# A change to a kernel

A Trainium2 kernel in raw Bass. Each change is traced through the code before it is run; then its result is given, and at the end why.

## The inputs

The reference program's inputs, by name, type and shape:

~~~text
L0_attn_x: float32 [8, 512, 128]
L0_attn_ln0_g: float32 [128]
L0_attn_ln0_b: float32 [128]
L0_attn_ln1_g: float32 [128]
L0_attn_ln1_b: float32 [128]
L0_attn_time_decay: float32 [128]
L0_attn_time_first: float32 [128]
L0_attn_tm_k: float32 [128]
L0_attn_tm_v: float32 [128]
L0_attn_tm_r: float32 [128]
L0_attn_Wk: float32 [128, 128]
L0_attn_Wv: float32 [128, 128]
L0_attn_Wr: float32 [128, 128]
L0_attn_Wo: float32 [128, 128]
L0_attn_cm_k: float32 [128]
L0_attn_cm_r: float32 [128]
L0_attn_Wck: float32 [128, 512]
L0_attn_Wcv: float32 [512, 128]
L0_attn_Wcr: float32 [128, 128]
L0_ffn_ln1_g: float32 [128]
L0_ffn_ln1_b: float32 [128]
L0_ffn_ln2_g: float32 [128]
L0_ffn_ln2_b: float32 [128]
L0_ffn_Wq: float32 [128, 128]
L0_ffn_Wk: float32 [128, 128]
L0_ffn_Wv: float32 [128, 128]
L0_ffn_Wo: float32 [128, 128]
L0_ffn_Wg: float32 [128, 8]
L0_ffn_W1: float32 [8, 128, 512]
L0_ffn_b1: float32 [8, 512]
L0_ffn_W2: float32 [8, 512, 128]
L0_ffn_b2: float32 [8, 128]
~~~

## The kernel

This version passes the check below. Parts that the changes do not touch are left out, as marked.

~~~python
from contextlib import ExitStack
import concourse.bass as bass
from concourse import mybir
F32 = mybir.dt.float32
F32R = mybir.dt.float32r
U32 = mybir.dt.uint32
ALU = mybir.AluOpType
ACT = mybir.ActivationFunctionType
AX_X = mybir.AxisListType.X
P = 128
EPS = 1e-5
VEC = ["L0_attn_ln0_g", "L0_attn_ln0_b", "L0_attn_ln1_g", "L0_attn_ln1_b", "L0_attn_time_decay",
# ... lines 13 to 16 left out
class Signal:
    def __init__(self, handle, per, start):
        self.sem, self.per, self.start = handle, per, start
    def at(self, b, k):
        return b * self.per + (k + self.start)
    def due(self, b, k):
        return not isinstance(b, int) or self.at(b, k) > self.start
class Chain:
    def __init__(self, engine, handle, per):
        self.engine, self.sem, self.per = engine, handle, per
    def begin(self, b, k=0):
        self.b, self.k = b, k
# ... lines 29 to 36 left out
    def end(self):
        assert self.k == self.per, (self.sem, self.k, self.per)
def build(nc, t, out):
    x = t["L0_attn_x"]
    B, T, C = x.shape
    NT = T // P
    F = t["L0_attn_Wck"].shape[1]
    NF = F // P
    E = t["L0_ffn_Wg"].shape[1]
    H, DH = 16, C // 16
    G = 4
    NG = H // G
    HW = P // G
    RS = 3 * DH
# ... lines 51 to 54 left out
    with ExitStack() as ctx:
# ... lines 56 to 59 left out
        def sig(name, per=1, start=0):
            return Signal(ctx.enter_context(nc.semaphore(name)), per, start)
# ... lines 62 to 86 left out
        ZA = sb("ZA", [P, NT, C])
# ... lines 88 to 92 left out
        K = sb("K", [P, T])
        V = sb("V", [P, T])
        R = sb("R", [P, T])
# ... lines 96 to 106 left out
        KK = EE
        RT = Z0
        X1 = sb("X1", [P, NT, C])
        Z1 = sb("Z1", [P, NT, C])
        HT = sb("HT", [P, T])
        QA = sb("QA", [P, NT, H, HW])
        KA = sb("KA", [P, NT, H, HW])
        VA = sb("VA", [P, NT, H, HW])
# ... lines 115 to 117 left out
        mvA = sb("mvA", [P, NT, 2])
        rsA = sb("rsA", [P, 4, NT])
# ... lines 120 to 124 left out
        PT = sb("PT", [P, 2 * G, T])
        CT = sb("CT", [P, T])
# ... lines 127 to 131 left out
        XZ = sb("XZ", [P, NT, C])
        RES = sb("RES", [P, NT, C])
        ZM = sb("ZM", [P, NT, C])
        MT = sb("MT", [P, T])
# ... lines 136 to 143 left out
        PR = sb("PR", [P, NT, E])
# ... lines 145 to 151 left out
        WT = sb("WT", [P, NT, E])
        WTT = CXT[0:E, :]
        psA = bank("psA", [P, T])
# ... lines 155 to 157 left out
        psX = bank("psX", [P, T])
# ... lines 159 to 162 left out
        s_w2 = sem("s_w2")
        s_ident = sem("s_ident")
        s_const = sem("s_const")
        s_colT = sem("s_colT")
        s_cols = sem("s_cols")
# ... lines 168 to 175 stand in the diff
            late, at = turns_late(name), USES.index(name)
            if not isinstance(b, int):
                before = use(3, name) - 3 * len(USES)
                return b * len(USES) + before
            own = b + late
            return sum(0 <= n - turns_late(u) < B and (n < own or i < at)
                       for n in range(-1, own + 1) for i, u in enumerate(USES))
        a_full = sem("a_full")
# ... lines 184 to 192 left out
        a_rstd = sig("a_rstd", 2)
# ... lines 194 to 206 left out
        z1_ready = sig("z1_ready")
        hi_ready = sig("hi_ready", 2)
        hi_copied = sig("hi_copied", 2)
# ... lines 210 to 214 left out
        m_ready = sig("m_ready", NG)
        v_full = sig("v_full", NG * NT)
        c_full = sig("c_full", NG)
        ct_ready = sig("ct_ready", NG)
        cx_ready = sig("cx_ready", NG)
        kept = sig("kept")
        X_CTX, X_OUT, X_ROWS, X_LOGITS, X_GATE, X_BIAS = range(6)
        x_full = sig("x_full", 6)
# ... lines 223 to 239 stand in the diff
        ml_ready = sig("ml_ready")
        ex_ready = sig("ex_ready")
        wt_ready = sig("wt_ready")
        out_done = sig("out_done", 16, start=16)
        dve_h, dve_a, dve_c = sem("dve_h"), sem("dve_a"), sem("dve_c")
# ... lines 245 to 248 left out
        def heads(ap):
            return ap.rearrange("p (c h d) -> p c h d", h=H, d=DH)
        def tokens(ap):
            return ap.rearrange("p (c n) -> p c n", c=NT)
        def apart(engine):
            i = int(engine is nc.gpsimd)
            idle_turn[i] = (idle_turn[i] + 1) % 16
            unread = idle[:, i, idle_turn[i]:idle_turn[i] + 1]
            if engine is nc.gpsimd:
# ... lines 258 to 265 stand in the diff
                turn(n, n + 1, n - 1, n - 2)
# ... lines 267 to 274 stand in the diff
                    for step in table.get(s, ()):
                        step(b)
        block = ctx.enter_context(nc.Block())
        @block.sync
        def _(sp):
            for i, n in enumerate(VEC):
                sp.dma_start(rows[i:i + 1, :], t[n].rearrange("(a n) -> a n", a=1)).then_inc(s_vec, 16)
            sp.dma_start(rows[NV:NV + E * NF, :],
                         t["L0_ffn_b1"].rearrange("e (c p) -> (e c) p", p=P)).then_inc(s_vec, 16)
            def load(b):
                if x_used.due(b, 0):
                    sp.wait_ge(x_used.sem, x_used.at(b, 0))
                sp.dma_start(X[:, :, :], x[b].rearrange("(c p) n -> p c n", p=P)).then_inc(x_in.sem, 16)
            def store(b):
# ... lines 289 to 294 stand in the diff
            sp.dma_start(wck[:, :], t["L0_attn_Wck"]).then_inc(s_sq, 16)
            sp.dma_start(wcv[:, :, :], t["L0_attn_Wcv"].rearrange("(c p) n -> p c n", p=P)).then_inc(s_sq, 16)
            sp.dma_start(wg[:, :], t["L0_ffn_Wg"]).then_inc(s_sq, 16)
            sp.dma_start(b2[:, :], t["L0_ffn_b2"]).then_inc(s_sq, 16)
            sp.dma_start(w1, t["L0_ffn_W1"].rearrange("e p f -> p e f")).then_inc(s_w1, 16)
            sp.dma_start(w2[:, :, :, :], t["L0_ffn_W2"].rearrange("e (c p) n -> p e c n", p=P)).then_inc(s_w2, 16)
            load(1)
            load(2)
            with sp.Fori(2, B - 1) as n:
# ... lines 304 to 307 left out
            sp.wait_ge(out_done.sem, out_done.at(B - 1, 16))
        N_VEC, N_SQ, N_CONST = 16 * (NV + 1), 16 * (len(SQUARE) + 4), 10 + E
        @block.gpsimd
        def _(pool):
# ... lines 312 to 329 left out
            own_a = Chain(pool, pool_a, 8)
            own_c = Chain(pool, pool_c, 1)
            def rstd(own, mv, rs, both):
                var = mv[:, :, 1]
                own.link(pool.tensor_scalar(rs[:, 1, :], var, EPS, None, ALU.add))
                last = pool.tensor_tensor(rs[:, 0, :], rs[:, 1, :], half[:, :], ALU.pow)
# ... lines 336 to 354 left out
            def head_shift(b):
                shift(b, "ZA").then_inc(hd_ready.sem, 1)
            def head_sigmoid(b):
                pool.wait_ge(a_taken, use(b, "R") + 1)
                apart(pool)
                pool.tensor_scalar(R[:, :], R[:, :], 0.5, 0.5, ALU.mult, ALU.add).then_inc(r_ready.sem, 1)
            def side(b):
                pool.wait_ge(exps_ready.sem, exps_ready.at(b, 1))
                pool.tensor_tensor(N2[:, :], EE[:, 3, :], V[:, :], ALU.mult).then_inc(n2_ready.sem, 1)
            def wkv_out(b):
                own_a.begin(b)
                pool.wait_ge(bb_ready.sem, bb_ready.at(b, 1))
                own_a.link(pool.tensor_tensor(D1[:, :], EE[:, 2, :], BB[:, 0:T], ALU.mult))
                pool.tensor_tensor(D1[:, :], D1[:, :], EE[:, 3, :], ALU.add).then_inc(d1_ready.sem, 1)
            def residual(b):
                pool.wait_ge(za_ready.sem, za_ready.at(b, 1))
                pool.tensor_tensor(Y1[:, :, :], Y1[:, :, :], X[:, :, :], ALU.add).then_inc(y1x_ready.sem, 1)
            def sigmoid(b):
                pool.wait_ge(a_taken, use(b, "rr") + 1)
# ... lines 374 to 379 stand in the diff
            def tail_shift(b):
                shift(b, "xc").then_inc(d_ready.sem, 1)
            def square(b):
                for f in range(NF):
# ... lines 384 to 405 stand in the diff
                own_c.begin(b)
                pool.wait_ge(c_stats.sem, c_stats.at(b, 1))
                apart(pool)
                rstd(own_c, mvC, rsC, False).then_inc(c_rstd.sem, 1)
                own_c.end()
            def c_split(b):
# ... lines 412 to 425 stand in the diff
            act.wait_ge(s_colT, 1)
            act.activation(cols[:, :], psA[:, 0:NV + E * NF], ACT.Copy).then_inc(s_cols, 1)
            act.wait_ge(s_cols, 1)
            act.activation(wdec[:, :], col["L0_attn_time_decay"], ACT.Exp).then_inc(s_dec, 1)
            act.wait_ge(s_const, N_CONST)
            act.activation(idle_act[:, :], half[:, 0:1], ACT.Copy).then_inc(h_taken.sem, 1)
            def affine(dst, src, g, c):
                return act.activation(dst, src, ACT.Identity, bias=col[c], scale=col[g])
            def head_rows(b):
                act.wait_ge(a_full, use(b, "ZA") + 1)
                affine(XA[:, 1:T + 1], psA[:, :], "L0_attn_ln0_g", "L0_attn_ln0_b").then_inc(a_taken, 1)
            def head_k(b):
                act.wait_ge(a_full, use(b, "K") + 1)
                act.activation(K[:, :], psA[:, :], ACT.Copy).then_inc(a_taken, 1)
            def head_v(b):
                act.wait_ge(a_full, use(b, "V") + 1)
                act.activation(V[:, :], psA[:, :], ACT.Copy).then_inc(a_taken, 1)
            def head_r(b):
                act.wait_ge(a_full, use(b, "R") + 1)
                act.activation(R[:, :], psA[:, :], ACT.Tanh, scale=0.5).then_inc(a_taken, 1)
            def wkv_exps(b):
                act.wait_ge(args_ready.sem, args_ready.at(b, 1))
                act.activation(EE[:, :, :], EE[:, :, :], ACT.Exp).then_inc(exps_ready.sem, 1)
            def rows_1(b):
                act.wait_ge(a_full, use(b, "xc") + 1)
                affine(XA[:, 1:T + 1], psA[:, :], "L0_attn_ln1_g", "L0_attn_ln1_b").then_inc(a_taken, 1)
            def relu(f):
                def step(b):
                    act.wait_ge(a_full, use(b, f"kk{f}") + 1)
                    act.activation(KK[:, f, :], psA[:, :], ACT.Relu).then_inc(a_taken, 1)
                return step
            def receptance(b):
                act.wait_ge(a_full, use(b, "rr") + 1)
                act.activation(RT[:, :, :], tokens(psA[:, :]), ACT.Tanh, scale=0.5).then_inc(a_taken, 1)
# ... lines 460 to 465 stand in the diff
                    act.activation(KT[:, g, :], psA[:, :], ACT.Copy).then_inc(a_taken, 1)
                return step
            def take_qt(g):
                def step(b):
                    act.wait_ge(a_full, use(b, f"qt{g}") + 1)
                    act.activation(Q1[:, g, :], psA[:, :], ACT.Copy).then_inc(a_taken, 1)
                return step
            def take_v(b):
                if v_full.due(b, 0):
                    act.wait_ge(v_full.sem, v_full.at(b, 0))
                act.wait_ge(a_full, use(b, "v") + 1)
                act.activation(VA[:, :, :, 0:DH], heads(psA[:, :]), ACT.Copy).then_inc(a_taken, 1)
            def q2(b, g):
                act.wait_ge(a_full, use(b, f"q2_{g}") + 1)
                act.activation(Q2[:, g % 2, :], psA[:, :], ACT.Copy).then_inc(a_taken, 1)
# ... lines 481 to 487 left out
            def c_ctx(b):
                act.wait_ge(x_full.sem, x_full.at(b, X_CTX + 1))
                act.activation(CXT[:, :], psX[:, :], ACT.Copy).then_inc(x_taken.sem, 1)
            def c_norm(b):
                act.wait_ge(x_full.sem, x_full.at(b, X_ROWS + 1))
                affine(MH[:, :], psX[:, :], "L0_ffn_ln2_g", "L0_ffn_ln2_b")
                affine(MT[:, :], psX[:, :], "L0_ffn_ln2_g", "L0_ffn_ln2_b").then_inc(x_taken.sem, 1)
            def c_gate(b):
                act.wait_ge(x_taken.sem, x_taken.at(b, X_LOGITS + 1))
                act.activation(EX[:, :, :], EX[:, :, :], ACT.Exp).then_inc(ex_ready.sem, 1)
            def c_gate_t(b):
# ... lines 499 to 516 stand in the diff
                        if k < NT and core is not None:
                            exps(core, g, k, 2 * i)
                            exps(core, g, k, 2 * i + 1)
                        if k >= NT and post is not None:
                            gelu(post, 2 * g + (k - NT) // 2, (k - NT) % 2 * 2 + i)
                        if k == 5 and i == 0:
# ... lines 523 to 530 stand in the diff
            pe.wait_ge(s_ident, 2)
            pe.wait_ge(s_vec, N_VEC)
            pe.transpose(psA[:, 0:NV + E * NF], rows[:, :], ident[0:NV + E * NF, 0:NV + E * NF]).then_inc(s_colT, 1)
            pe.wait_ge(s_cols, 1)
            pe.wait_ge(s_const, N_CONST)
            pe.wait_ge(s_sq, N_SQ)
            def transposes(dst, src):
                for c in range(NT):
                    last = pe.transpose(chunk(dst, c), src[:, c, :], ident[:, :])
                return last
            def to_tokens(dst, src, w):
                for c in range(NT):
                    last = pe.matmul(chunk(dst, c), chunk(src, c), w, start=True, stop=True)
                return last
            def head_rows(b):
                pe.wait_ge(zh_ready.sem, zh_ready.at(b, 1))
                if not isinstance(b, int) or b > 0:
                    pe.wait_ge(a_taken, use(b, "ZA"))
                transposes(psA, ZA).then_inc(a_full, 1)
            def head_k(b):
                pe.wait_ge(hmix_ready.sem, hmix_ready.at(b, 1))
                pe.wait_ge(a_taken, use(b, "K"))
                pe.matmul(psA[:, :], sq["L0_attn_Wk"][:, :], MK[:, :], start=True, stop=True).then_inc(a_full, 1)
            def head_v(b):
                pe.wait_ge(hmix_ready.sem, hmix_ready.at(b, 2))
                pe.wait_ge(a_taken, use(b, "V"))
# ... lines 557 to 561 left out
            def time_mix_out(b):
# ... lines 563 to 565 left out
            def rows_1(b):
# ... lines 567 to 569 left out
            def channel_mix_in(f):
                def step(b):
                    if f == 0:
                        pe.wait_ge(mix_ready.sem, mix_ready.at(b, 1))
                    pe.wait_ge(a_taken, use(b, f"kk{f}"))
                    pe.matmul(psA[:, :], chunk(wck, f), MK[:, :], start=True, stop=True).then_inc(a_full, 1)
                return step
            def receptance(b):
# ... lines 578 to 580 left out
            def channel_mix_out():
                for c in range(NT):
                    for f in range(NF):
                        last = pe.matmul(chunk(psA, c), chunk(KK[:, f, :], c), wcv[:, f, :],
                                         start=(f == 0), stop=(f == NF - 1))
                return last
            def channel_mix(b):
# ... lines 588 to 590 left out
            def rows_2(b):
# ... lines 592 to 594 left out
            def project_k(b):
# ... lines 596 to 598 left out
            def project_q(b):
                pe.wait_ge(a_taken, use(b, "q"))
                to_tokens(psA, HT, sq["L0_ffn_Wq"][:, :]).then_inc(a_full, 1)
            def project_v(b):
                pe.wait_ge(a_taken, use(b, "v"))
                to_tokens(psA, HT, sq["L0_ffn_Wv"][:, :]).then_inc(a_full, 1)
            def turn_k(g):
                def step(b):
                    pe.wait_ge(hi_copied.sem, hi_copied.at(b, 1))
                    pe.wait_ge(a_taken, use(b, f"kt{g}"))
                    transposes(psA, KA[:, :, g * G:(g + 1) * G, :].rearrange("p c h w -> p c (h w)")).then_inc(a_full, 1)
                return step
            def turn_q(g):
                def step(b):
                    pe.wait_ge(hi_copied.sem, hi_copied.at(b, 2))
                    pe.wait_ge(a_taken, use(b, f"qt{g}"))
                    transposes(psA, QA[:, :, g * G:(g + 1) * G, :].rearrange("p c h w -> p c (h w)")).then_inc(a_full, 1)
                return step
# ... lines 617 to 641 left out
            def times_v(b, g, c):
# ... lines 643 to 646 left out
                for j in range(G):
                    r = slice(j * HW, (j + 1) * HW)
                    last = pe.matmul(psV[r, :], VA[:, c, g * G + j, :], PT[:, (c % 2) * G + j, :],
                                     start=(c == 0), stop=(c == NT - 1))
                last.then_inc(v_full.sem, 1)
            def context(b, g):
                pe.wait_ge(ct_ready.sem, ct_ready.at(b, g + 1))
                for c in range(NT):
                    last = pe.transpose(chunk(psV, c), chunk(CT, c), ident[:, :])
                last.then_inc(c_full.sem, 1)
            def c_ctx(b):
                pe.wait_ge(cx_ready.sem, cx_ready.at(b, NG))
                if x_taken.due(b, X_CTX):
                    pe.wait_ge(x_taken.sem, x_taken.at(b, X_CTX))
                transposes(psX, CX[:, :, :, :].rearrange("p c h d -> p c (h d)")).then_inc(x_full.sem, 1)
            def c_out(b):
                pe.wait_ge(x_taken.sem, x_taken.at(b, X_OUT))
                to_tokens(psX, CXT, sq["L0_ffn_Wo"][:, :]).then_inc(x_full.sem, 1)
            def c_norm(b):
# ... lines 666 to 668 left out
            def c_logits(b):
                pe.wait_ge(x_taken.sem, x_taken.at(b, X_LOGITS))
                for c in range(NT):
                    last = pe.matmul(psX[:, c * E:(c + 1) * E], chunk(MT, c), wg[:, :], start=True, stop=True)
                last.then_inc(x_full.sem, 1)
            def c_gate(b):
                pe.wait_ge(wt_ready.sem, wt_ready.at(b, 1))
                pe.wait_ge(x_taken.sem, x_taken.at(b, X_GATE))
                for c in range(NT):
                    last = pe.transpose(chunk(psX[0:E, :], c), WT[:, c, :], ident[:, :])
                last.then_inc(x_full.sem, 1)
            def c_bias(b):
                pe.wait_ge(x_taken.sem, x_taken.at(b, X_BIAS))
                to_tokens(psX, WTT, b2[:, :]).then_inc(x_full.sem, 1)
            def hidden(b, core, e, f):
# ... lines 684 to 686 left out
                if n % (2 * NF) == 0 and core is not None:
                    pe.wait_ge(t_taken.sem, t_taken.at(core, (n // (2 * NF) + 1) * NT * G))
# ... lines 689 to 697 left out
            def expert(b, e, c, f):
                if c == 0 and f == 0:
                    pe.wait_ge(s_w2, 16)
                    pe.wait_ge(h_taken.sem, h_taken.at(b, (e + 1) * NF))
                    pe.wait_ge(y_taken.sem, y_taken.at(b, e))
                last = pe.matmul(chunk(psY, c), chunk(H1[:, e % 2, f, :], c), w2[:, e, f, :],
                                 start=(f == 0), stop=(f == NF - 1))
# ... lines 705 to 741 stand in the diff
                        if k == NT and core is not None:
                            times_v(core, g, NT - 1)
                        if k == 5 and nxt is not None:
# ... lines 745 to 769 stand in the diff
            own_h = Chain(dve, dve_h, 3)
            own_a = Chain(dve, dve_a, 8)
            own_m = Chain(dve, dve_m, NG)
            own_x = Chain(dve, dve_x, NG)
            own_c = Chain(dve, dve_c, 13)
            dve.wait_ge(s_dec, 1)
            dve.tensor_scalar(wdec[:, :], wdec[:, :], -1.0, None, ALU.mult).then_inc(s_wrow, 1)
            dve.memset(wrow[:, :], 0.0).then_inc(s_wrow, 1)
            dve.wait_ge(s_wrow, 2)
            dve.tensor_scalar(wrow[:, :], wrow[:, :], wdec[:, 0:1], None, ALU.add).then_inc(s_wrow, 1)
            dve.wait_ge(s_wrow, 3)
            dve.wait_ge(s_const, N_CONST)
            dve.tensor_copy(idle_dve[:, :], half[:, 0:1]).then_inc(y_taken.sem, 1)
            def split_w1():
# ... lines 784 to 786 left out
                dve.tensor_tensor(w1l[:, :, :], w1, w1h[:, :, :].bitcast(F32), ALU.subtract).then_inc(s_w1s, 1)
            def stats(own, src, st, mv):
                for c in range(NT):
                    last = dve.bn_stats(st[:, c, :], src[:, c, :])
# ... lines 791 to 793 left out
                for c in range(NT):
                    last = dve.bn_aggr(mv[:, c, :], st[:, c, :])
                return last
            def normed(dst, src, mv, rs):
                for c in range(NT):
                    last = dve.tensor_scalar(dst[:, c, :], src[:, c, :], mv[:, c, 0:1], rs[:, c:c + 1],
                                             ALU.subtract, ALU.mult)
                return last
# ... lines 802 to 808 left out
            def head_norm(b):
                dve.wait_ge(h_rstd.sem, h_rstd.at(b, 1))
                normed(ZA, X, mvH, rsH[:, 3, :]).then_inc(zh_ready.sem, 1)
# ... lines 812 to 816 left out
            def wkv_args(b):
                dve.wait_ge(a_taken, use(b, "K") + 1)
# ... lines 819 to 821 left out
                dve.tensor_tensor(EE[:, 1, :], K[:, :], PP[:, 1:T + 1], ALU.subtract)
                own_h.link(dve.scalar_tensor_tensor(out=DD[:, :], in0=K[:, :], scalar=col["L0_attn_time_first"],
                                                    in1=PP[:, 0:T], op0=ALU.add, op1=ALU.subtract))
                dve.tensor_scalar(EE[:, 2, :], DD[:, :], 0.0, -1.0, ALU.max, ALU.mult)
                dve.tensor_scalar(EE[:, 3, :], DD[:, :], 0.0, None, ALU.min).then_inc(args_ready.sem, 1)
                own_h.end()
            def wkv_scans(b):
                own_a.begin(b)
                dve.wait_ge(exps_ready.sem, exps_ready.at(b, 1))
                dve.wait_ge(a_taken, use(b, "V") + 1)
                dve.tensor_tensor_scan(BB[:, 1:T + 1], EE[:, 0, :], EE[:, 1, :], 0.0, ALU.mult, ALU.add).then_inc(bb_ready.sem, 1)
# ... lines 833 to 838 stand in the diff
                dve.wait_ge(r_ready.sem, r_ready.at(b, 1))
                own_a.link(dve.tensor_tensor(N1[:, :], N1[:, :], R[:, :], ALU.mult))
                dve.wait_ge(d1_ready.sem, d1_ready.at(b, 1))
# ... lines 842 to 847 stand in the diff
                stats(own_a, Y1, stA, mvA).then_inc(a_stats.sem, 1)
            def norm_1(b):
                dve.wait_ge(a_rstd.sem, a_rstd.at(b, 1))
                normed(ZA, Y1, mvA, rsA[:, 0, :]).then_inc(za_ready.sem, 1)
            def mixes(b):
                dve.wait_ge(d_ready.sem, d_ready.at(b, 1))
# ... lines 854 to 859 stand in the diff
                dve.wait_ge(y1x_ready.sem, y1x_ready.at(b, 1))
                dve.wait_ge(a_taken, use(b, "kv") + 1)
                if kept.due(b, 0):
                    dve.wait_ge(kept.sem, kept.at(b, 0))
                dve.tensor_tensor(X1[:, :, :], RT[:, :, :], Y1[:, :, :], ALU.add).then_inc(x_used.sem, 1)
                dve.wait_ge(x_used.sem, x_used.at(b, 1))
                stats(own_a, X1, stA, mvA).then_inc(a_stats.sem, 1)
                own_a.end()
# ... lines 868 to 883 stand in the diff
            def maximum(b, g, u):
                c, j = divmod(u, G)
                n = g * NT * G + u
                dve.wait_ge(s_full.sem, s_full.at(b, n + 1))
                dve.tensor_reduce(NM[:, c, g * G + j:g * G + j + 1], psS[:, n % 2, :], AX_X, ALU.max,
                                  negate=True).then_inc(s_taken.sem, 1)
            def maxima_beside_q(b, g):
                own_m.begin(b, g)
                dve.wait_ge(s_taken.sem, s_taken.at(b, (g + 1) * NT * G))
                hs = slice(g * G, (g + 1) * G)
                own_m.link(dve.tensor_copy(QA[:, :, hs, RS].bitcast(F32R), NM[:, :, hs]))
                dve.tensor_tensor(QA[:, :, hs, RS + 1], NM[:, :, hs], QA[:, :, hs, RS],
                                  ALU.subtract).then_inc(m_ready.sem, 1)
# ... lines 897 to 899 left out
            def context(b, g):
# ... lines 901 to 907 left out
                dve.tensor_tensor(CX[:, :, g * G:(g + 1) * G, :], ctx4[:, :, :, 0:DH],
                                  RD[:, :, :].unsqueeze(3).to_broadcast([P, NT, G, DH]), ALU.mult).then_inc(cx_ready.sem, 1)
                if g == NG - 1:
                    own_x.end()
            def c_ctx(b):
                own_c.begin(b)
                dve.wait_ge(kept.sem, kept.at(b, 1))
                dve.wait_ge(x_full.sem, x_full.at(b, X_OUT + 1))
                dve.tensor_tensor(XZ[:, :, :], tokens(psX[:, :]), XZ[:, :, :], ALU.add)
                dve.tensor_tensor(Y3[:, :, :], tokens(psX[:, :]), Z1b[:, :, :], ALU.add).then_inc(x_taken.sem, 1)
                dve.wait_ge(x_taken.sem, x_taken.at(b, X_OUT + 1))
                stats(own_c, Y3, stC, mvC).then_inc(c_stats.sem, 1)
            def c_norm(b):
                dve.wait_ge(c_rstd.sem, c_rstd.at(b, 1))
                normed(ZM, Y3, mvC, rsC[:, 0, :]).then_inc(zm_ready.sem, 1)
# ... lines 923 to 933 stand in the diff
                own_c.step(dve.tensor_tensor(PR[:, :, :], EX[:, :, :], bc(g2[:, :]), ALU.mult))
                own_c.wait()
                apart(dve)
                for c in range(NT):
                    last = dve.max(M8[:, c, :], PR[:, c, :])
                own_c.step(last)
                own_c.wait()
                apart(dve)
                for c in range(NT):
                    last = dve.max_index(I8[:, c, :], M8[:, c, :], PR[:, c, :])
                own_c.link(last)
                own_c.link(dve.tensor_copy(IF[:, :, :], I8[:, :, 0:2]))
                experts = iota[:, :].unsqueeze(1).to_broadcast([P, NT, E])
                dve.tensor_tensor(K0[:, :, :], experts, bc(IF[:, :, 0]), ALU.is_equal)
                own_c.link(dve.tensor_tensor(K1[:, :, :], experts, bc(IF[:, :, 1]), ALU.is_equal))
                own_c.link(dve.tensor_tensor(K0[:, :, :], K0[:, :, :], K1[:, :, :], ALU.add))
                own_c.link(dve.tensor_tensor(K1[:, :, :], PR[:, :, :], K0[:, :, :], ALU.mult))
# ... lines 951 to 988 stand in the diff
                        maxima_beside_q(nxt, (g + 1) % NG)
# ... lines 990 to 1003 stand in the diff
                       "L0_ffn_W2", "L0_ffn_b2"]
def kernel(**inputs):
    import numpy as _np
    import concourse.bacc as _bacc
# ... lines 1008 to 1020 left out
~~~

## The check

Each version is built for the chip and then run in the instruction-level simulator with its race detector on. The run must end, and the outputs must be finite and agree with the reference within bounds. A version can fail by a data race, a semaphore race, a deadlock, NaN or inf, wrong values, a read of memory that it has not written, or a refusal by the build. The simulator fills memory that was never written with NaN and refuses most reads of bytes that still belong to an earlier tile. The race detector takes semaphore waits and drains, with what follows from them, as order. Queue order serves between TensorE's matmuls and transposes, except in the row-tile case below; on another engine it does not order a compute instruction's write after an earlier compute instruction's read, whatever the distance. It also counts as data races, when nothing orders them, two engines on one PSUM bank and 32-partition quadrant, reads included; two matmuls from different row tiles of one tiling mode into one bank and quadrant; and two Pool instructions in which different Q7 cores both read or both write the same 16 partitions, the cores being counted from each operand's start partition. A wait on an engine's compute instruction covers its earlier compute instructions. Most reads of SBUF or PSUM bytes last written under another tensor's name are refused, padding included.

## Change 1, to the kernel above

~~~diff
--- before.py
+++ after.py
@@ -168,8 +168,8 @@
         s_dec = sem("s_dec")
         s_wrow = sem("s_wrow")
         s_w1s = sem("s_w1s")
-        USES = ["kt2", "qt2", "kt3", "qt3", "q2_1", "wo", "xc", "kk0", "q2_2", "kk1", "kk2", "kk3", "rr", "kv", "zh", "k", "q2_3",
-                "kt0", "q", "ZA", "qt0", "K", "V", "R", "kt1", "qt1", "q2_0", "v"]
+        USES = ["kt2", "qt2", "kt3", "qt3", "q2_1", "wo", "xc", "kk0", "kk1", "q2_2", "kk2", "kk3", "rr", "kv", "zh", "k",
+                "kt0", "q2_3", "q", "ZA", "qt0", "K", "V", "R", "kt1", "qt1", "q2_0", "v"]
         def turns_late(u):
             return -1 if u.isupper() else int(u in ("q2_1", "q2_2", "q2_3", "kt2", "qt2", "kt3", "qt3"))
         def use(b, name):
@@ -223,17 +223,13 @@
         x_taken = sig("x_taken", 6)
         h_full = sig("h_full", E * NF)
         h_taken = sig("h_taken", E * NF, start=1)
-        y_full = sig("y_full", E)
+        y_full = sig("y_full", E, start=1)
         y_taken = sig("y_taken", E, start=1)
         SCORES = (0, 4, 4, 4, 4, 0, 0, 0)
         def score_tiles(k):
             return range(sum(SCORES[:k]), sum(SCORES[:k + 1]))
-        def expert_chunks(s):
-            if s < 6:
-                return []
-            if s < 30:
-                return [divmod(s - 6, NT)]
-            return [(6, 2 * (s - 30)), (6, 2 * (s - 30) + 1)]
+        def expert_chunk(s):
+            return divmod((s - 6) % SLOTS, NT)
         c_stats = sig("c_stats")
         c_rstd = sig("c_rstd")
         zm_ready = sig("zm_ready")
@@ -258,8 +254,15 @@
                 engine.tensor_tensor(unread, half[:, 0:1], half[:, 0:1], ALU.mult)
             else:
                 engine.tensor_copy(unread, half[:, 0:1])
+        SLOTS, PER = 8 * NG, 8
+        FIRST, FIRST_HEAD = 6, 20
+        def roles(tail, head, core, post, first=FIRST):
+            for s in range(first, SLOTS):
+                yield s, tail, head, core, post, None
+            for s in range(FIRST):
+                yield s, head, None, tail, core, post
         def over(engine, turn):
-            turn(None, 0, None, None, slots=range(FIRST_HEAD, SLOTS))
+            turn(None, 0, None, None, FIRST_HEAD)
             turn(0, 1, None, None)
             turn(1, 2, 0, None)
             with engine.Fori(2, B - 1) as n:
@@ -267,8 +270,6 @@
             turn(B - 1, None, B - 2, B - 3)
             turn(None, None, B - 1, B - 2)
             turn(None, None, None, B - 1)
-        SLOTS, PER = 8 * NG, 8
-        FIRST_HEAD = 20
         def extras(s, *parts):
             for b, table in parts:
                 if b is not None:
@@ -289,6 +290,7 @@
                 sp.wait_ge(y_taken.sem, y_taken.at(b, E))
                 sp.dma_start(out[b].rearrange("(c p) n -> p c n", p=P), RES[:, :, :]).then_inc(out_done.sem, 16)
             sp.sem_inc(out_done.sem, 16)
+            sp.sem_inc(y_full.sem, 1)
             load(0)
             for n in SQUARE:
                 sp.dma_start(sq[n][:, :], t[n]).then_inc(s_sq, 16)
@@ -374,6 +376,7 @@
                 apart(pool)
                 pool.tensor_scalar(RT[:, :, :], RT[:, :, :], 0.5, 0.5, ALU.mult, ALU.add).then_inc(rt_ready.sem, 1)
             def norm_1(b):
+                own_a.begin(b, 1)
                 pool.wait_ge(a_stats.sem, a_stats.at(b, 1))
                 apart(pool)
                 rstd(own_a, mvA, rsA, False).then_inc(a_rstd.sem, 1)
@@ -384,22 +387,22 @@
                     pool.wait_ge(a_taken, use(b, f"kk{f}") + 1)
                     pool.tensor_tensor(KK[:, f, :], KK[:, f, :], KK[:, f, :], ALU.mult).then_inc(kk_ready.sem, 1)
             def norm_2(b):
+                own_a.begin(b, 2)
                 pool.wait_ge(a_stats.sem, a_stats.at(b, 2))
                 apart(pool)
                 rstd(own_a, mvA, rsA, True).then_inc(a_rstd.sem, 1)
                 own_a.end()
-            def copy_k(b):
-                pool.wait_ge(hi_ready.sem, hi_ready.at(b, 1))
+            def residual_2(b):
+                pool.wait_ge(a_rstd.sem, a_rstd.at(b, 2))
                 apart(pool)
-                pool.tensor_copy(KA[:, :, :, 2 * DH:RS], KA[:, :, :, 0:DH]).then_inc(hi_copied.sem, 1)
-            def copy_q(b):
-                pool.wait_ge(hi_ready.sem, hi_ready.at(b, 2))
-                apart(pool)
-                pool.tensor_copy(QA[:, :, :, DH:2 * DH], QA[:, :, :, 0:DH]).then_inc(hi_copied.sem, 1)
+                for c in range(NT):
+                    last = pool.tensor_scalar(Z1[:, c, :], X1[:, c, :], mvA[:, c, 0:1], rsA[:, 0, c:c + 1],
+                                              ALU.subtract, ALU.mult)
+                last.then_inc(z1_ready.sem, 1)
             def keep(b):
                 pool.wait_ge(z1_ready.sem, z1_ready.at(b, 1))
-                if x_taken.due(b - 1, X_BIAS + 1):
-                    pool.wait_ge(x_taken.sem, x_taken.at(b - 1, X_BIAS + 1))
+                if y_taken.due(b - 1, 1):
+                    pool.wait_ge(y_taken.sem, y_taken.at(b - 1, 1))
                 pool.tensor_tensor(XZ[:, :, :], X1[:, :, :], Z1[:, :, :], ALU.add)
                 pool.tensor_scalar(Z1b[:, :, :], Z1[:, :, :], 1.0, None, ALU.mult).then_inc(kept.sem, 1)
             def c_norm(b):
@@ -412,14 +415,14 @@
                 pool.wait_ge(x_taken.sem, x_taken.at(b, X_ROWS + 1))
                 pool.tensor_tensor(ML[:, :], MT[:, :], MH[:, :].bitcast(F32), ALU.subtract).then_inc(ml_ready.sem, 1)
             HEAD = {21: (head_norm,), 24.5: (head_shift,), 27.5: (head_sigmoid,)}
-            TAIL = {4: (side,), 5: (wkv_out,), 9: (norm_1,), 11: (tail_shift,), 12: (residual,), 13: (square,), 15.5: (sigmoid,), 17: (norm_2,),
-                    21: (copy_k,), 22: (copy_q,)}
+            TAIL = {4: (side,), 5: (wkv_out,), 9: (norm_1,), 10.5: (tail_shift,), 11.5: (residual,), 13: (square,), 15.5: (sigmoid,), 17: (norm_2,),
+                    18: (residual_2,)}
             CORE = {12: (keep,)}
             POST = {0: (c_norm,), 3: (c_split,)}
-            def turn(tail, head, core, post, slots=range(SLOTS)):
-                for s in slots:
-                    extras(s, (post, POST), (core, CORE), (tail, TAIL), (head, HEAD))
-                    extras(s + 0.5, (post, POST), (core, CORE), (tail, TAIL), (head, HEAD))
+            def turn(*elements):
+                for s, tail, head, core, post, past in roles(*elements):
+                    for at in (s, s + 0.5):
+                        extras(at, (post, POST), (core, CORE), (tail, TAIL), (head, HEAD))
             over(pool, turn)
         @block.scalar
         def _(act):
@@ -460,6 +463,16 @@
             def rows_2(b):
                 act.wait_ge(a_full, use(b, "zh") + 1)
                 affine(HT[:, :], psA[:, :], "L0_ffn_ln1_g", "L0_ffn_ln1_b").then_inc(a_taken, 1)
+            def split_k(b):
+                act.wait_ge(a_full, use(b, "k") + 1)
+                act.activation(KA[:, :, :, 0:DH].bitcast(F32R), heads(psA[:, :]), ACT.Copy).then_inc(hi_ready.sem, 1)
+                act.wait_ge(hi_ready.sem, hi_ready.at(b, 1))
+                act.activation(KA[:, :, :, 2 * DH:RS], KA[:, :, :, 0:DH], ACT.Copy).then_inc(hi_copied.sem, 1)
+            def split_q(b):
+                act.wait_ge(a_full, use(b, "q") + 1)
+                act.activation(QA[:, :, :, 0:DH].bitcast(F32R), heads(psA[:, :]), ACT.Copy).then_inc(hi_ready.sem, 1)
+                act.wait_ge(hi_ready.sem, hi_ready.at(b, 2))
+                act.activation(QA[:, :, :, DH:2 * DH], QA[:, :, :, 0:DH], ACT.Copy).then_inc(hi_copied.sem, 1)
             def take_kt(g):
                 def step(b):
                     act.wait_ge(a_full, use(b, f"kt{g}") + 1)
@@ -499,18 +512,18 @@
                 act.wait_ge(x_full.sem, x_full.at(b, X_GATE + 1))
                 act.activation(WTT, psX[0:E, :], ACT.Copy).then_inc(x_taken.sem, 1)
             def gelu(b, e, f):
-                if e >= 2 and f == 0:
+                if f == 0 and y_full.due(b, e - 1):
                     act.wait_ge(y_full.sem, y_full.at(b, e - 1))
                 act.wait_ge(h_full.sem, h_full.at(b, e * NF + f + 1))
                 act.activation(H1[:, e % 2, f, :], psT[:, f % 2, :], ACT.Gelu_apprx_tanh,
                                bias=cols[:, NV + e * NF + f:NV + e * NF + f + 1]).then_inc(h_taken.sem, 1)
             HEAD = {23.5: (head_rows,), 26: (head_k,), 26.5: (head_v,), 27: (head_r,)}
-            TAIL = {0: (wkv_exps,), 10.5: (rows_1,), 12.5: (relu(0),), 13.5: (relu(1),), 14: (relu(2),), 14.5: (relu(3),), 15: (receptance,),
-                    19: (rows_2,), 21.5: (take_kt(0),), 24.5: (take_qt(0),), 28: (take_kt(1),), 28.5: (take_qt(1),), 29.5: (take_v,)}
+            TAIL = {0: (wkv_exps,), 10: (rows_1,), 12: (relu(0),), 12.5: (relu(1),), 13.5: (relu(2),), 14: (relu(3),), 14.5: (receptance,),
+                    19: (rows_2,), 20: (split_k,), 21: (take_kt(0),), 22: (split_q,), 24.5: (take_qt(0),), 28: (take_kt(1),), 28.5: (take_qt(1),), 30.5: (take_v,)}
             CORE = {0.5: (take_kt(2),), 1: (take_qt(2),), 2: (take_kt(3),), 3: (take_qt(3),)}
-            POST = {2: (c_norm,), 4: (c_gate,), 9: (c_gate_t,)}
-            def turn(tail, head, core, post, slots=range(SLOTS)):
-                for s in slots:
+            POST = {2: (c_norm,), 4: (c_gate,), 13: (c_gate_t,)}
+            def turn(*elements):
+                for s, tail, head, core, post, past in roles(*elements):
                     g, k = divmod(s, PER)
                     for i in range(2):
                         extras(s + i / 2, (post, POST), (core, CORE), (head, HEAD), (tail, TAIL))
@@ -523,8 +536,8 @@
                             nxt = core if g + 1 < NG else tail
                             if nxt is not None:
                                 q2(nxt, (g + 1) % NG)
-                if core is not None:
-                    c_ctx(core)
+                    if s == SLOTS - 1 and core is not None:
+                        c_ctx(core)
             over(act, turn)
         @block.tensor
         def _(pe):
@@ -705,37 +718,37 @@
                 if c == NT - 1 and f == NF - 1:
                     last.then_inc(y_full.sem, 1)
             HEAD = {23.5: (head_rows,), 26: (head_k,), 26.5: (head_v,), 27: (head_r,)}
-            TAIL = {8: (time_mix_out,), 10.5: (rows_1,), 12.5: (channel_mix_in(0),), 13.5: (channel_mix_in(1),),
-                    14: (channel_mix_in(2),), 14.5: (channel_mix_in(3),), 15: (receptance,), 16: (channel_mix,), 19: (rows_2,),
-                    20.5: (project_k,), 21.5: (turn_k(0),), 22: (project_q,), 24: (turn_q(0),), 28: (turn_k(1),), 28.5: (turn_q(1),),
-                    29.5: (project_v,)}
+            TAIL = {8: (time_mix_out,), 10: (rows_1,), 12: (channel_mix_in(0),), 12.5: (channel_mix_in(1),),
+                    13.5: (channel_mix_in(2),), 14: (channel_mix_in(3),), 14.5: (receptance,), 15.5: (channel_mix,), 18.5: (rows_2,),
+                    20: (project_k,), 21: (turn_k(0),), 22: (project_q,), 24: (turn_q(0),), 28: (turn_k(1),), 28.5: (turn_q(1),),
+                    30.5: (project_v,)}
             CORE = {0.5: (turn_k(2),), 1: (turn_q(2),), 2: (turn_k(3),), 3: (turn_q(3),)}
-            POST = {0: (c_out,), 2: (c_norm,), 3: (c_logits,), 9: (c_gate,), 9.5: (c_bias,)}
-            def turn(tail, head, core, post, slots=range(SLOTS)):
-                for s in slots:
+            POST = {0: (c_out,), 2: (c_norm,), 3: (c_logits,), 12.5: (c_gate,), 14: (c_bias,)}
+            def turn(*elements):
+                for s, tail, head, core, post, past in roles(*elements):
                     g, k = divmod(s, PER)
                     nxt = core if g + 1 < NG else tail
                     tiles = score_tiles(k) if nxt is not None else ()
-                    chunks = expert_chunks(s) if post is not None else ()
-                    early = [(e, c) for e, c in chunks if c == NT - 1 or s == SLOTS - 1]
-                    late = [(e, c) for e, c in chunks if c == 0 or s == SLOTS - 2]
-                    mid = [(e, c) for e, c in chunks if (e, c) not in early + late]
-                    for e, c in early:
+                    now = (post, POST), (core, CORE), (head, HEAD), (tail, TAIL)
+                    e, c = expert_chunk(s)
+                    experts = past if s < FIRST else post
+                    early, late = c == NT - 1, c == 0
+                    if early and experts is not None:
                         for f in range(NF):
-                            expert(post, e, c, f)
-                    extras(s, (post, POST), (core, CORE), (head, HEAD), (tail, TAIL))
+                            expert(experts, e, c, f)
+                    extras(s, *now)
                     if k < NT:
                         for j in range(G):
                             if core is not None:
                                 score_t(core, post, g, k, j)
                             if j >= G - len(tiles):
                                 score(nxt, (g + 1) % NG, tiles[j - G + len(tiles)])
-                            for e, c in mid:
-                                expert(post, e, c, j)
+                            if not early and not late and experts is not None:
+                                expert(experts, e, c, j)
                             if k and j == 1 and core is not None:
                                 times_v(core, g, k - 1)
                             if j == 1:
-                                extras(s + 0.5, (post, POST), (core, CORE), (head, HEAD), (tail, TAIL))
+                                extras(s + 0.5, *now)
                     else:
                         for u in tiles[:len(tiles) // 2]:
                             score(nxt, (g + 1) % NG, u)
@@ -745,25 +758,21 @@
                             q2(nxt, (g + 1) % NG)
                         if post is not None:
                             hidden(post, core, 2 * g + (k - NT) // 2, (k - NT) % 2 * 2)
-                        for e, c in mid:
+                        if not early and not late and experts is not None:
                             for f in range(NF):
-                                expert(post, e, c, f)
+                                expert(experts, e, c, f)
                         for u in tiles[len(tiles) // 2:]:
                             score(nxt, (g + 1) % NG, u)
-                        extras(s + 0.5, (post, POST), (core, CORE), (head, HEAD), (tail, TAIL))
+                        extras(s + 0.5, *now)
                         if post is not None:
                             hidden(post, core, 2 * g + (k - NT) // 2, (k - NT) % 2 * 2 + 1)
                         if k == 5 and core is not None:
                             context(core, g)
-                    for e, c in late:
+                    if late and experts is not None:
                         for f in range(NF):
-                            expert(post, e, c, f)
-                if core is not None:
-                    c_ctx(core)
-                if post is not None:
-                    for c in range(NT):
-                        for f in range(NF):
-                            expert(post, E - 1, c, f)
+                            expert(experts, e, c, f)
+                    if s == SLOTS - 1 and core is not None:
+                        c_ctx(core)
             over(pe, turn)
         @block.vector
         def _(dve):
@@ -833,6 +842,7 @@
                 own_a.link(dve.tensor_tensor(EV[:, :], EE[:, 1, :], V[:, :], ALU.mult))
                 own_a.link(dve.tensor_tensor_scan(AA[:, 1:T + 1], EE[:, 0, :], EV[:, :], 0.0, ALU.mult, ALU.add))
             def wkv_out(b):
+                own_a.begin(b, 2)
                 own_a.link(dve.tensor_tensor(N1[:, :], EE[:, 2, :], AA[:, 0:T], ALU.mult))
                 dve.wait_ge(n2_ready.sem, n2_ready.at(b, 1))
                 own_a.link(dve.tensor_tensor(N1[:, :], N1[:, :], N2[:, :], ALU.add))
@@ -842,6 +852,7 @@
                 own_a.link(dve.reciprocal(D1[:, :], D1[:, :]))
                 dve.tensor_tensor(GT[:, :], N1[:, :], D1[:, :], ALU.mult).then_inc(g_ready.sem, 1)
             def stats_1(b):
+                own_a.begin(b, 6)
                 dve.wait_ge(a_full, use(b, "wo") + 1)
                 dve.tensor_tensor(Y1[:, :, :], tokens(psA[:, :]), Z0[:, :, :], ALU.add).then_inc(a_taken, 1)
                 dve.wait_ge(a_taken, use(b, "wo") + 1)
@@ -854,6 +865,7 @@
                 for m, n in ((MK, "L0_attn_cm_k"), (MR, "L0_attn_cm_r")):
                     mix(m, n).then_inc(mix_ready.sem, 1)
             def stats_2(b):
+                own_a.begin(b, 7)
                 dve.wait_ge(rt_ready.sem, rt_ready.at(b, 1))
                 dve.wait_ge(a_full, use(b, "kv") + 1)
                 dve.tensor_tensor(RT[:, :, :], tokens(psA[:, :]), RT[:, :, :], ALU.mult).then_inc(a_taken, 1)
@@ -868,16 +880,11 @@
             def norm_2(b):
                 dve.wait_ge(a_rstd.sem, a_rstd.at(b, 2))
                 normed(ZA, X1, mvA, rsA[:, 3, :]).then_inc(za_ready.sem, 1)
-                normed(Z1, X1, mvA, rsA[:, 0, :]).then_inc(z1_ready.sem, 1)
             def split_k(b):
-                dve.wait_ge(a_full, use(b, "k") + 1)
-                dve.tensor_copy(KA[:, :, :, 0:DH].bitcast(F32R), heads(psA[:, :])).then_inc(hi_ready.sem, 1)
                 dve.wait_ge(hi_ready.sem, hi_ready.at(b, 1))
                 dve.tensor_tensor(KA[:, :, :, DH:2 * DH], heads(psA[:, :]), KA[:, :, :, 0:DH],
                                   ALU.subtract).then_inc(a_taken, 1)
             def split_q(b):
-                dve.wait_ge(a_full, use(b, "q") + 1)
-                dve.tensor_copy(QA[:, :, :, 0:DH].bitcast(F32R), heads(psA[:, :])).then_inc(hi_ready.sem, 1)
                 dve.wait_ge(hi_ready.sem, hi_ready.at(b, 2))
                 dve.tensor_tensor(QA[:, :, :, 2 * DH:RS], heads(psA[:, :]), QA[:, :, :, 0:DH],
                                   ALU.subtract).then_inc(a_taken, 1)
@@ -923,11 +930,13 @@
             def bc(v):
                 return v.unsqueeze(2).to_broadcast([P, NT, E])
             def c_gate(b):
+                own_c.begin(b, 1)
                 dve.wait_ge(x_full.sem, x_full.at(b, X_LOGITS + 1))
                 logits = psX[:, 0:NT * E].rearrange("p (c e) -> p c e", e=E)
                 own_c.link(dve.tensor_reduce(g1[:, :], logits, AX_X, ALU.max))
                 dve.tensor_tensor(EX[:, :, :], logits, bc(g1[:, :]), ALU.subtract).then_inc(x_taken.sem, 1)
             def c_top(b):
+                own_c.begin(b, 2)
                 dve.wait_ge(ex_ready.sem, ex_ready.at(b, 1))
                 own_c.link(dve.tensor_reduce(g1[:, :], EX[:, :, :], AX_X, ALU.add))
                 own_c.link(dve.reciprocal(g2[:, :], g1[:, :]))
@@ -951,38 +960,43 @@
                 own_c.link(dve.tensor_reduce(g1[:, :], K1[:, :, :], AX_X, ALU.add))
                 own_c.link(dve.reciprocal(g2[:, :], g1[:, :]))
                 dve.tensor_tensor(WT[:, :, :], K1[:, :, :], bc(g2[:, :]), ALU.mult).then_inc(wt_ready.sem, 1)
+                own_c.end()
             def c_bias(b):
                 dve.wait_ge(x_full.sem, x_full.at(b, X_BIAS + 1))
-                dve.wait_ge(out_done.sem, out_done.at(b, 0))
-                dve.tensor_tensor(RES[:, :, :], tokens(psX[:, :]), XZ[:, :, :], ALU.add).then_inc(x_taken.sem, 1)
+                dve.wait_ge(y_taken.sem, y_taken.at(b, 2))
+                dve.tensor_tensor(RES[:, :, :], tokens(psX[:, :]), RES[:, :, :], ALU.add).then_inc(x_taken.sem, 1)
             def add_expert(b, e):
                 dve.wait_ge(y_full.sem, y_full.at(b, e + 1))
                 if e == 0:
+                    dve.wait_ge(out_done.sem, out_done.at(b, 0))
+                elif e == 2:
                     dve.wait_ge(x_taken.sem, x_taken.at(b, X_BIAS + 1))
                 else:
                     dve.wait_ge(y_taken.sem, y_taken.at(b, e))
+                before = XZ if e == 0 else RES
                 for c in range(NT):
                     last = dve.scalar_tensor_tensor(out=RES[:, c, :], in0=chunk(psY, c), scalar=WT[:, c, e:e + 1],
-                                                    in1=RES[:, c, :], op0=ALU.mult, op1=ALU.add)
+                                                    in1=before[:, c, :], op0=ALU.mult, op1=ALU.add)
                 last.then_inc(y_taken.sem, 1)
-                if e == E - 1:
-                    own_c.end()
             HEAD = {21: (head_stats,), 23: (head_norm,), 25: (head_mixes,), 28.5: (wkv_args,)}
-            TAIL = {5: (wkv_scans,), 6: (wkv_out,), 8.5: (stats_1,), 9.5: (norm_1,), 12: (mixes,), 16.5: (stats_2,), 18: (norm_2,),
+            TAIL = {5: (wkv_scans,), 6: (wkv_out,), 8.5: (stats_1,), 9.5: (norm_1,), 11.5: (mixes,), 16: (stats_2,), 18: (norm_2,),
                     20.5: (split_k,), 22: (split_q,)}
-            POST = {0: (c_ctx,), 1.5: (c_norm,), 3: (c_gate,), 6.5: (c_top,), 9.5: (c_bias,)}
-            def turn(tail, head, core, post, slots=range(SLOTS)):
-                for s in slots:
+            POST = {0: (c_ctx,), 1.5: (c_norm,), 3: (c_gate,), 6.5: (c_top,), 14.5: (c_bias,)}
+            def turn(*elements):
+                for s, tail, head, core, post, past in roles(*elements):
                     g, k = divmod(s, PER)
                     nxt = core if g + 1 < NG else tail
                     tiles = score_tiles(k) if nxt is not None else ()
+                    now = (post, POST), (tail, TAIL), (head, HEAD)
+                    e, c = expert_chunk(s)
+                    experts = past if s < FIRST else post
                     if k == 5 and core is not None:
                         context_t(core, g)
-                    extras(s, (post, POST), (tail, TAIL), (head, HEAD))
+                    extras(s, *now)
                     for u in tiles[:len(tiles) // 2]:
                         maximum(nxt, (g + 1) % NG, u)
                     if k < NT:
-                        extras(s + 0.5, (post, POST), (tail, TAIL), (head, HEAD))
+                        extras(s + 0.5, *now)
                     for u in tiles[len(tiles) // 2:]:
                         maximum(nxt, (g + 1) % NG, u)
                     if k == NT and nxt is not None:
@@ -990,14 +1004,10 @@
                     if k == 6 and core is not None:
                         context(core, g)
                     if k >= NT:
-                        extras(s + 0.5, (post, POST), (tail, TAIL), (head, HEAD))
-                    if post is not None:
-                        for e, c in expert_chunks(s):
-                            if c == NT - 1:
-                                add_expert(post, e)
-                if post is not None:
-                    add_expert(post, E - 1)
-                if isinstance(tail, int) and tail == 0:
+                        extras(s + 0.5, *now)
+                    if c == NT - 1 and experts is not None:
+                        add_expert(experts, e)
+                if elements[0] is None and elements[1] is not None:
                     split_w1()
             over(dve, turn)
 _INS = VEC + SQUARE + ["L0_attn_x", "L0_attn_Wck", "L0_attn_Wcv", "L0_ffn_Wg", "L0_ffn_W1", "L0_ffn_b1",
~~~

### Trace

1. The hunks in order.
- USES: kk1 moves before q2_2, kt0 before q2_3.
- y_full gets start=1; expert_chunks becomes expert_chunk.
- roles() makes a turn run slots 6..31, then 0..5 with the roles shifted and `past` added.
- SP adds `sp.sem_inc(y_full.sem, 1)`.
- Pool: chain begins, residual_2 (Z1), copy_k and copy_q dropped, keep waits on y_taken, slots moved.
- ACT: split_k and split_q (KA, QA, psA); the gelu wait; slots; c_ctx placed at slot 31.
- PE: slots and the expert loop.
- DVE: chain begins; the Z1 norm and the KA, QA high copies go; c_bias and add_expert change (RES, XZ, WT, y_taken, out_done); split_w1 moves.

2. psA order. PE by slot: kt2 0.5, qt2 1, kt3 2, qt3 3, q2_1 at 5, wo 8, xc 10, kk0 12, kk1 12.5, q2_2 at 13, kk2 13.5, kk3 14, rr 14.5, kv 15.5, zh 18.5, k 20, kt0 21, q2_3 after it in slot 21, q 22, ZA 23.5, qt0 24, K, V, R 26 to 27, kt1 28, qt1 28.5, q2_0 29, v 30.5. That is the new USES list, and the takers follow the same order.

3. Roles. The first turn gives slots 20..31 head 0, then 0..5 tail 0. turn(1,2,0,None) ends with core 1, post 0. The last turn runs 6..31 with post B-1 alone, then 0..5 with past B-1. (s-6)%32 gives e=0 at slots 6..9, e=6 at 30, 31, 0, 1, and e=7 at 2..5, so all 32 chunks are met once.

4. Can the late end of expert 7 stall SP? Lines 304 to 307 are left out but unchanged. A store(n-2) ahead of load(n+1) would already have stalled the earlier version, whose expert 7 also ended after the head's slot 21. Closed.

5. y_full. With start=1, at(0,1)=2: one from SP and one from expert 0. For b=1, e=0 the wait is 8: SP's one plus seven experts, so expert 6 has freed H1[:,0]. Could two PE increments stand in for SP's? The sem_inc precedes the s_sq DMAs that PE awaits, so it comes first. For b=0 and e=0 or 1, at(b,e-1) is 0 or 1, not above start, so there is no wait.

6. Chains. DVE own_c: one link in c_ctx, begin 1 and one in c_gate, begin 2 and eleven in c_top, 13 in all, so end() in c_top holds. own_a: 2, then 6, then 7, then 8. Pool's unprinted links in rstd stay uncounted.

7. residual_2 reads X1, mvA and rsA and writes Z1. a_rstd at 2 covers the rstd values and Pool's earlier keep, which read Z1 for the previous element. Does DVE overwrite mvA for b+1 too early? DVE awaits n2_ready of b+1 in wkv_out, a later Pool instruction than residual_2(b), so no. `X1` is next written after kept.

8. split_k on ACT: the write of KA[0:DH] is followed by hi_ready; ACT's copy awaits hi_ready and leaves psA alone; DVE reads psA after hi_ready. No two engines are on the bank together. split_q is the same on QA. DVE's a_taken does not cover ACT's copy, but turn_k and turn_q await hi_copied.

9. RES and XZ. add_expert 0 reads XZ, written in c_ctx; the wait on x_taken at X_OUT + 1 there covers that write. Expert 1 awaits y_taken at 1, c_bias awaits 2, expert 2 awaits x_taken at X_BIAS + 1, later ones y_taken. keep(b) awaits y_taken at (b-1, 1), after XZ's last read. The old result in RES is guarded by out_done at (b,0). These close.

10. WT. add_expert has `scalar=WT[:, c, e:e+1]`; c_top ends with `dve.tensor_tensor(WT[:, :, :], ...).then_inc(wt_ready.sem, 1)`. Formerly expert 0 awaited x_taken at X_BIAS + 1, which came through PE c_gate (awaiting wt_ready), ACT and PE c_bias. That wait now sits at e == 2, and c_gate is at 12.5, while add_expert 0 comes at slot 9. What orders the WT read now?

11. A middle turn: after c_top at 6.5, stats_1 at 8.5 awaits a_taken raised by its own Y1 instruction, and a wait covers the engine's earlier instructions. Closed. turn(None, None, B-1, B-2): there is no tail, but slot 9 has four maxima; psS has two buffers, so a later score's s_full would follow an s_taken from a slot 9 maximum, after WT (the score's wait is not printed). Plausibly closed.

12. turn(None, None, None, B-1): tail, head and core are None. DVE's work after c_top: slots 7 and 8 hold nothing (`tiles` is empty, no POST entry), and slot 9 has c = 3, so add_expert(B-1, 0). Its waits are y_full at (B-1, 1) and out_done at (B-1, 0).
- y_full comes from PE expert 0, which awaits s_w2, h_taken at NF and y_taken at (B-1, 0). h_taken comes from ACT gelu, which awaits h_full and y_full only. That y_taken is add_expert(B-2, 7), at slot 5, before c_top.
- out_done comes from store(B-2), which awaits y_taken at (B-2, E), again slot 5.
None of them follows wt_ready. PE's c_gate, the only printed waiter on it, is issued after expert chunk 3 of e=0.

13. So in the last turn the instruction after the WT write on DVE reads WT as a per-partition scalar with no semaphore from that write. The last own_c link covers g2, not WT. Does DVE's queue order suffice? The Trainium skill's VectorE page says the DRAIN does not make a same-engine read after a write safe, and measured a [P,1] scalar operand stale with no semaphore between. The check grants queue order to TensorE only in such terms. The kernel itself links every other such pair.

14. split_w1 now runs after the first turn, before any core work; its DMA waits on nothing unresolved. Not a fault.

15. Forecast: the one fault found is certain in program structure: the final turn's WT write and its read by expert 0 have nothing between them. The simulator may still give right values, but the race detector should report it. Steps 2 to 5 show no deadlock ahead of it.

Verdict before the run: it fails with a data race (chance of passing: 14 in 100).

### Result

The version failed with a data race.

~~~text
RaceCondition: Single-core race (core 0)
READ(WT) without proper synchronization with prior op WRITE(WT) which is DVE instruction #1749, but this READ is only synchronized with DVE instructions through #1748.
Prior Instruction I-7526 : DVE TensorTensor wait:S[dve_c]>=104 out=[dt.float32@WT_set:[[32, 128], [1, 32]]] in=[dt.float32@K1_set:[[32, 128], [1, 32]], dt.float32@g2_set:[[4, 128], [1, 4], [0, 8]]] op=AluOpType.mult  update:S[wt_ready]++1
Current Instruction I-7529 : DVE TensorScalarPtr wait:S[out_done]>=128 out=[dt.float32@RES_set:[[512, 128], [1, 128]]] in=[dt.float32@psY_set:[[512, 128], [1, 128]], dt.float32@WT_set:[[32, 128], [1, 1]], dt.float32@XZ_set:[[512, 128], [1, 128]]] op0=AluOpType.mult reverse0=False op1=AluOpType.add reverse1=False apply_transpose=False is_tensor_scalar_addr=False is_scalar_tensor_tensor=True is_tensor_tensor_scan=False negate_second_output=False 
~~~

## Trying a fix

Step 13 found this fault: `READ(WT)` by I-7529 is `add_expert(B - 1, 0)`, and the prior write, DVE #1749, ends `c_top`. Its wait `out_done>=128` reaches only #1748. Expert 0 must await `wt_ready`, since the moved `x_taken` wait cannot precede expert 2.

~~~diff
--- before.py
+++ after.py
@@ -969,4 +969,5 @@
                 dve.wait_ge(y_full.sem, y_full.at(b, e + 1))
                 if e == 0:
+                    dve.wait_ge(wt_ready.sem, wt_ready.at(b, 1))
                     dve.wait_ge(out_done.sem, out_done.at(b, 0))
                 elif e == 2:
~~~

The wait for b + 1 counts of `wt_ready` covers the WT write of the same element, and `c_top` always comes earlier on DVE, so no deadlock arises. The next element's increment is issued after this wait, and no count changes. Experts 1 to 7 follow through `y_taken` and `x_taken`. The run reached b = 7, so a hidden fault could lie mainly in the rest of the last turn, where the printed waits look complete. Chance of passing: 91 in 100.

The patched version passed the check.

The pass confirms that the added wait removes the reported race; the patched version was not run on a chip. It cures the fault: expert 0 now awaits the WT write itself. In turns where other waits already ordered the read it is redundant, and no part of the change is lost. "Its wait `out_done>=128` reaches only #1748" is false: that count follows the store after `add_expert(B - 2, 7)`, before `c_top`; #1748 is reached through `dve_c`.

## Why change 1 failed

The rule that decides is in the check's text: semaphore waits and drains count as order, and queue order serves between TensorE instructions only, except across row tiles. Before the change, the wait on `x_taken.at(b, X_BIAS + 1)` protected expert 0, since PE's gate transpose stood on the way to that count.

A chip may be harmed too. The Trainium skill's VectorE page measured a `[P, 1]` scalar read stale by the very next DVE op. Here that op is the first of expert 0's four instructions, which could apply the previous element's gate weight. Whether the other waits would hide it is not run.

The trace in hindsight. The forecast was right. Steps 10, 12 and 13 decided it, and they hold: the wait moved to expert 2, and in the last turn nothing on DVE stood in for it. Step 11 rested partly on the score's unprinted wait, and step 4 on the unprinted SP loop. The closing sentence of step 13, on every other pair being linked, is more than the printed lines show. The added wait is the patched version's one difference and that version passed, so the doubts about SP stalling, the `y_full` start count and `split_w1` are settled for the check.

To carry over. When a change moves a wait to a later loop step, list everything that wait ordered, including same-engine writes it covered through other engines, and test the first and last turns, where neighbouring work that supplied order by chance is missing.
